# A change to a kernel

A Trainium2 kernel in Tile for eight cores. Each change is traced through the code before it is run; then its result is given, and at the end why.

## The inputs

From the reference program:

~~~python
kernel_name = 'mk_decoder_postln_d1_seqx_r8_509149'
~~~

The reference program's inputs, by name, type and shape, before any split over the cores:

~~~text
x: bfloat16 [4, 256, 256]
ctx_2048: bfloat16 [4, 256, 256]
mask_BxSxS2_ff0: bfloat16 [4, 256, 256]
L0_attn_Wqkv: bfloat16 [256, 2560]
L0_attn_Wo: bfloat16 [2048, 256]
L0_xattn_wq: bfloat16 [256, 256]
L0_xattn_bq: bfloat16 [256]
L0_xattn_wk: bfloat16 [256, 256]
L0_xattn_bk: bfloat16 [256]
L0_xattn_wv: bfloat16 [256, 256]
L0_xattn_bv: bfloat16 [256]
L0_xattn_wo: bfloat16 [256, 256]
L0_xattn_bo: bfloat16 [256]
L0_ffn_Wr: bfloat16 [16, 256]
L0_ffn_br: bfloat16 [16]
L0_ffn_W1: bfloat16 [1024, 256]
L0_ffn_W2: bfloat16 [256, 1024]
~~~

## The kernel

This version passes the check below.

~~~python
import numpy as np
import concourse.bass as bass
import concourse.tile as tile
from concourse import mybir
F32 = mybir.dt.float32
BF = mybir.dt.bfloat16
FH = mybir.dt.float16
ALU = mybir.AluOpType
ACTF = mybir.ActivationFunctionType
AX = mybir.AxisListType
MAGIC = 1536.0
NEG = -1.0e30
ORDER = ((3, 256), (0, 64), (1, 128), (2, 192))
def input_shard_spec():
    return {
        "x": (("core_a", "core_b"), None, None),
        "ctx_2048": (("core_a", "core_b"), None, None),
        "mask_BxSxS2_ff0": (("core_a", "core_b"), None, None),
    }
def _tables():
    d = 128
    inv = 1.0 / (10000.0 ** (np.arange(0, d, 2, dtype=np.float32) / d))
    ang = np.outer(np.arange(256, dtype=np.float32), inv).astype(np.float32)
    cos = np.concatenate([np.cos(ang), np.cos(ang)], axis=1).T
    sin = np.concatenate([np.sin(ang), np.sin(ang)], axis=1).T
    sgn = np.where(np.arange(128) < 64, 1.0, -1.0)[:, None].astype(np.float32)
    neg = -60000.0
    blobs = []
    for h in range(2):
        pos = 2 * np.arange(128) + h
        ms = []
        for b, n in ORDER:
            m = np.where(np.arange(n)[None, :] <= pos[b * 32:b * 32 + 32, None], 0.0, neg)
            ms.append(np.concatenate([m] * 4, axis=0))
        blobs.append(np.concatenate(ms, axis=1))
    tabh = np.stack(blobs).astype(np.float16)
    he = np.zeros((128, 2), np.float32)
    for i in range(128):
        he[i, (i // 16) % 2] = 1.0
    tabc = np.concatenate([cos, -sin * sgn, np.eye(128), he], axis=1).astype(np.float16)
    e16 = np.zeros((16, 1024), np.float16)
    for f in range(1024):
        e16[f // 64, f] = 1.0
    return np.ascontiguousarray(tabh), np.ascontiguousarray(tabc), e16
def kernel(tc, ins, outs):
    nc = tc.nc
    out = outs[0]
    tabh_np, tabc_np, e16_np = _tables()
    tabh_d = nc.inline_tensor(tabh_np, name="tabh")
    tabc_d = nc.inline_tensor(tabc_np, name="tabc")
    e16_d = nc.inline_tensor(e16_np, name="e16")
    x_d, ctx_d, mask_d = ins["x"], ins["ctx_2048"], ins["mask_BxSxS2_ff0"]
    with (
        tc.sbuf_pool(name="w", bufs=1) as wp,
        tc.sbuf_pool(name="r", bufs=4) as rp,
        tc.psum_pool(name="ps", bufs=1) as pp,
    ):
        cnt = [0]
        def W(shape, dt=FH, name=None):
            cnt[0] += 1
            return wp.tile(shape, dt, name=f"{name or 't'}_{cnt[0]}")
        NB = {"s": 3, "tp": 2, "mm": 2, "y": 1}
        class Pinned:
            def __init__(self, eng):
                self.eng = eng
            def __getattr__(self, name):
                f = getattr(self.eng, name)
                def call(*a, **k):
                    r = f(*a, **k)
                    tc.keep_in_program_order(r)
                    return r
                return call
        pe_, act, dve, pool = Pinned(nc.tensor), Pinned(nc.scalar), Pinned(nc.vector), Pinned(nc.gpsimd)
        def PS(tag, shape, dt=F32):
            cnt[0] += 1
            return pp.tile(shape, dt, name=f"{tag}_{cnt[0]}", tag=tag, bufs=NB[tag])
        cuts = (0, 16, 48, 80, 112, 128)
        evt = [W([128, 8, 256], BF, name=f"every{i}") for i in range(5)]
        evs = [evt[i][cuts[i]:cuts[i + 1]] for i in range(5)]
        wqkv_d = ins["L0_attn_Wqkv"].rearrange("(t p) n -> p t n", p=128)
        wqkv = W([128, 2, 2560], BF, name="wqkv")
        xT = W([128, 2, 256], BF, name="xT")
        nc.sync.dma_start_transpose(out=xT[:], in_=x_d[0, :, :])
        nc.scalar.dma_start(out=wqkv[:, :, 2048:2304], in_=wqkv_d[:, :, 2048:2304])
        tabc = W([128, tabc_np.shape[1]], name="tabc")
        nc.scalar.dma_start(out=tabc[:], in_=tabc_d[:, :])
        cosk, sink = tabc[:, 0:256], tabc[:, 256:512]
        ident = tabc[:, 512:640]
        nc.scalar.dma_start(out=wqkv[:, :, 0:512], in_=wqkv_d[:, :, 0:512])
        pid = nc.sync.partition_id()
        h = pid % 2
        cmask = W([128, 640], name="tabh")
        nc.sync.dma_start(out=cmask[:], in_=tabh_d[bass.ds(h, 1), :, :].rearrange("o p n -> p (o n)"))
        nc.scalar.dma_start(out=wqkv[:, :, 512:1024], in_=wqkv_d[:, :, 512:1024])
        nc.scalar.dma_start(out=wqkv[:, :, 2304:2560], in_=wqkv_d[:, :, 2304:2560])
        nc.sync.dma_start(out=wqkv[:, :, 1024:2048], in_=wqkv_d[:, :, 1024:2048])
        wo_a = W([128, 16, 256], BF, name="woa")
        nc.sync.dma_start(out=wo_a[:], in_=ins["L0_attn_Wo"].rearrange("(h p) n -> p h n", p=128))
        ctxT = W([128, 2, 256], BF, name="ctxT")
        wkT = W([128, 2, 256], BF, name="wkT")
        wvT = W([128, 2, 256], BF, name="wvT")
        w1T = W([128, 2, 1024], BF, name="w1T")
        w2T = W([128, 8, 256], BF, name="w2T")
        wrT = W([128, 2, 16], BF, name="wrT")
        nc.sync.dma_start_transpose(out=wrT[:], in_=ins["L0_ffn_Wr"][:, :])
        nc.sync.dma_start_transpose(out=ctxT[:], in_=ctx_d[0, :, :])
        nc.sync.dma_start_transpose(out=wkT[:], in_=ins["L0_xattn_wk"][:, :])
        nc.sync.dma_start_transpose(out=wvT[:], in_=ins["L0_xattn_wv"][:, :])
        nc.sync.dma_start_transpose(out=w1T[:], in_=ins["L0_ffn_W1"][:, :])
        nc.sync.dma_start_transpose(out=w2T[:], in_=ins["L0_ffn_W2"][:, :])
        maskt = W([128, 256], BF, name="maskt")
        nc.sync.dma_start(out=maskt[:].unsqueeze(1), in_=mask_d[0].rearrange("(i two) c -> i two c", two=2)[:, bass.ds(h, 1), :])
        peb = [W([128, 384], name="pe") for _ in range(4)]
        for p in range(4):
            pool.memset(peb[p][:], 0.0)
        wqn = W([128, 2, 256], BF, name="wqn")
        won = W([128, 2, 256], BF, name="won")
        bqk = W([128, 2, 2], BF, name="bqk")
        brow = W([1, 528], BF, name="brow")
        e16 = W([16, 1024], name="e16")
        pool.dma_start(out=wqn[:], in_=ins["L0_xattn_wq"].rearrange("(t p) n -> p t n", p=128))
        nc.sync.dma_start(out=bqk[:, 0, :], in_=ins["L0_xattn_bq"].rearrange("(t p) -> p t", p=128))
        nc.sync.dma_start(out=bqk[:, 1, :], in_=ins["L0_xattn_bk"].rearrange("(t p) -> p t", p=128))
        nc.sync.dma_start(out=won[:], in_=ins["L0_xattn_wo"].rearrange("(t p) n -> p t n", p=128))
        nc.sync.dma_start(out=brow[:, 0:256], in_=ins["L0_xattn_bv"].rearrange("(o n) -> o n", o=1))
        nc.sync.dma_start(out=brow[:, 256:512], in_=ins["L0_xattn_bo"].rearrange("(o n) -> o n", o=1))
        nc.sync.dma_start(out=brow[:, 512:528], in_=ins["L0_ffn_br"].rearrange("(o n) -> o n", o=1))
        nc.sync.dma_start(out=e16[:], in_=e16_d[:, :])
        ones = W([1, 128], name="ones")
        dve.memset(ones[:], 1.0)
        mhalf = W([128, 1], F32, name="mhalf")
        dve.memset(mhalf[:], -0.5)
        lnsts = W([128, 3, 9], F32, name="lnsts")
        dve.memset(lnsts[:], 0.0)
        dve.memset(lnsts[:, :, 8:9], 256 * 1e-5)
        scr = W([128, 1], F32, name="scr")
        act.activation(scr[:], mhalf[:], ACTF.Tanh)
        wz = W([128, 512], name="wz")
        dve.memset(wz[:], 0.0)
        def warm(n, rhs, lhs):
            wps = PS("mm", [128, 512])
            for _ in range(n):
                pe_.matmul(wps[:], lhsT=lhs, rhs=rhs, start=True, stop=True)
        warm(5, wz[:], wz[:, 0:128])
        def fill(n, ps, cols=512):
            for _ in range(n):
                pe_.matmul(ps[:, 0:cols], lhsT=wz[:, 0:128], rhs=wz[:, 0:cols], start=True, stop=True)
        vpid = nc.vector.partition_id()
        vh = vpid % 2
        xoT = W([128, 2, 128], BF, name="xoT")
        dve.tensor_copy(xoT[:].unsqueeze(2), xT[:].rearrange("p t (i two) -> p t two i", two=2)[:, :, bass.ds(vh, 1), :])
        csq = W([128, 2, 128], name="csq")
        tv = tabc[:, 0:512].rearrange("p (m i two) -> p m two i", m=2, two=2)
        dve.tensor_copy(csq[:, 0].unsqueeze(1), tv[:, 0, bass.ds(vh, 1), :])
        dve.tensor_scalar(csq[:, 1].unsqueeze(1), tv[:, 1, bass.ds(vh, 1), :], -1.0, None, ALU.mult)
        cosq, sinq = csq[:, 0], csq[:, 1]
        def k_mm(g):
            kp = PS("mm", [128, 2, 256])
            lo = 2048 + g * 128
            for t in range(2):
                pe_.matmul(kp[:, 0, :], lhsT=wqkv[:, t, lo:lo + 128], rhs=xT[:, t, :], start=(t == 0), stop=(t == 1))
            for s in range(2):
                for t in range(2):
                    pe_.matmul(kp[s * 64:s * 64 + 64, 1, :], lhsT=wqkv[:, t, lo + 64 - s * 64:lo + 128 - s * 64],
                               rhs=xT[:, t, :], start=(t == 0), stop=(t == 1))
            return kp
        kr = W([128, 2, 2, 256], name="kr")
        cs = tabc[:, 0:512].rearrange("p (m n) -> p m n", m=2)
        def k_rope(src, g):
            kt = W([128, 2, 256], name=f"kt{g}")
            dve.tensor_tensor(kt[:], src, cs, ALU.mult)
            return kt
        def k_add(eng, kt, g):
            eng.tensor_tensor(kr[:, 0, g], kt[:, 0], kt[:, 1], ALU.add)
            eng.tensor_tensor(kr[0:64, 1, g], kt[64:128, 0], kt[64:128, 1], ALU.add)
            eng.tensor_tensor(kr[64:128, 1, g], kt[0:64, 0], kt[0:64, 1], ALU.add)
        kp0 = k_mm(0)
        k_add(dve, k_rope(kp0[:], 0), 0)
        def wq_scale(wn, am=None):
            if am is None:
                am = W([128, 2], F32, name="wam")
                dve.tensor_reduce(am[:], wn[:], AX.X, ALU.max, apply_absolute_value=True)
            sc = W([128, 2], F32, name="wsc")
            dve.tensor_scalar(sc[:], am[:], 1.0 / 127.0, 1e-8, ALU.mult, ALU.max)
            iv = W([128, 2], F32, name="wiv")
            dve.reciprocal(iv[:], sc[:])
            return sc, iv
        def wq_clip(eng, wn, iv):
            a = W([128, 2, 256], name="wqa")
            b = W([128, 2, 256], name="wqb")
            for i in range(2):
                eng.tensor_scalar(a[:, i], wn[:, i], iv[:, i:i + 1], MAGIC, ALU.mult, ALU.add)
            for i in range(2):
                eng.tensor_scalar(b[:, i], a[:, i], MAGIC - 127.0, MAGIC + 127.0, ALU.max, ALU.min)
            return b
        qa = W([128, 4, 16, 32], name="qa")
        qb = W([128, 4, 16, 32], name="qb")
        cq = cosq.rearrange("p (b t) -> p b t", b=4).unsqueeze(1).to_broadcast([128, 4, 4, 32])
        sq = sinq.rearrange("p (b t) -> p b t", b=4).unsqueeze(1).to_broadcast([128, 4, 4, 32])
        def q_mm(c, tag):
            qps = PS(tag, [128, 4, 128])
            for j in range(4):
                hd = c * 4 + j
                for t in range(2):
                    pe_.matmul(qps[:, j, :], lhsT=wqkv[:, t, hd * 128:(hd + 1) * 128], rhs=xoT[:, t, :],
                               start=(t == 0), stop=(t == 1))
            return qps
        def q_evac(qps, c):
            qsb = W([128, 4, 128], name=f"qsb{c}")
            act.copy(qsb[:], qps[:])
            return qsb
        def q_rope(qsb, c):
            srcv = qsb[:].rearrange("p h (b t) -> p h b t", b=4)
            for q, tab in ((qa, cq), (qb, sq)):
                (pool if q is qb and c >= 1 else dve).tensor_tensor(q[:, :, c * 4:(c + 1) * 4, :].rearrange("p b h t -> p h b t"), srcv, tab, ALU.mult)
        q0 = q_mm(0, "s")
        qs0 = q_evac(q0, 0)
        q_rope(qs0, 0)
        q1 = q_mm(1, "s")
        qs1 = q_evac(q1, 1)
        kp1 = k_mm(1)
        q_rope(qs1, 1)
        kc1 = W([128, 2, 256], name="kc1")
        act.copy(kc1[:], kp1[:])
        SC = 0.08838834764831845 / 30.0
        outT = W([128, 16, 4, 32], name="outT")
        sums = W([128, 16], F32, name="sums")
        rinv = W([128, 16], F32, name="rinv")
        nmx = W([128, 16], F32, name="nmx")
        units = (((3, 0, 256), (0, 256, 64)), ((1, 0, 128), (2, 128, 192)))
        cofs = (0, 320)
        pTs = [W([128, 2, 3, 128], name="pT") for _ in range(4)]
        sp, pes, tpt = {}, {}, {}
        def S(p):
            if p > 7:
                return
            sps = sp[p] = PS("s", [128, 320])
            hq = p // 2
            for blk, lo, n in units[p % 2]:
                for m in range(2):
                    pe_.matmul(sps[:, lo:lo + n], lhsT=(qa, qb)[m][:, blk, 4 * hq:4 * hq + 4, :], rhs=kr[:, m, hq // 2, 0:n],
                               start=(m == 0), stop=(m == 1))
        def tanh(p):
            if p < 8:
                act.activation(sp[p][:], sp[p][:], ACTF.Tanh, scale=SC)
        def rowmax(p, i):
            if p > 7:
                return
            blk, lo, n = units[p % 2][i]
            co = cofs[p % 2] + lo
            k = 2 * p + i
            dve.tensor_tensor_reduce(out=sp[p][:, lo:lo + n], in0=sp[p][:, lo:lo + n], in1=cmask[:, co:co + n],
                                     scale=-30.0, scalar=3.0e38, op0=ALU.add, op1=ALU.min, accum_out=nmx[:, k:k + 1])
        def exp_(p):
            pes[p] = peb[p % 4]
            for i, (blk, lo, n) in enumerate(units[p % 2]):
                k = 2 * p + i
                act.activation(pes[p][:, lo:lo + n], sp[p][:, lo:lo + n], ACTF.Exp, scale=-1.0,
                               bias=nmx[:, k:k + 1], accum_out=sums[:, k:k + 1])
        def recip(p):
            dve.reciprocal(rinv[:, 2 * p:2 * p + 2], sums[:, 2 * p:2 * p + 2])
        def norm(p):
            for i, (blk, lo, n) in enumerate(units[p % 2]):
                k = 2 * p + i
                if p < 6:
                    pool.tensor_scalar(pes[p][:, lo:lo + n], pes[p][:, lo:lo + n], rinv[:, k:k + 1], 0.0, ALU.mult, ALU.add)
                else:
                    dve.tensor_scalar(pes[p][:, lo:lo + n], pes[p][:, lo:lo + n], rinv[:, k:k + 1], None, ALU.mult)
        chunks = (((3, 0), (3, 1), (0, 0)), ((1, 0), (2, 0), (2, 1)))
        def transp(p):
            tpt[p] = PS("tp", [128, 3, 128], FH)
            for i in range(3):
                pe_.transpose(tpt[p][:, i, :], pes[p][:, i * 128:(i + 1) * 128], ident)
        def evacP(p, cp=dve.tensor_copy):
            if p >= 0:
                cp(pTs[p // 2][:, p % 2], tpt[p][:])
        pvs = {}
        def pv(quad):
            g, pT = quad // 2, pTs[quad]
            o = pvs[quad] = PS("mm", [128, 4, 4, 32])
            for u in range(2):
                for i, (blk, kb) in enumerate(chunks[u]):
                    pe_.matmul(o[:, blk], lhsT=vsb[:, kb, g * 128:(g + 1) * 128], rhs=pT[:, u, i, :],
                               start=(kb == 0), stop=(kb == 1 or blk < 2))
        def pv_evac(quad):
            ov = outT[:, quad * 4:(quad + 1) * 4].rearrange("p h b t -> p b h t")
            (dve.tensor_copy if quad == 0 else act.copy)(ov, pvs[quad][:])
        yps = PS("y", [128, 256])
        def wo_mm(quad, i0=0, i1=4):
            for hd in range(quad * 4 + i0, quad * 4 + i1):
                pe_.matmul(yps[:], lhsT=outT[:, hd, :, :], rhs=wo_a[:, hd, :], start=(hd == 0), stop=(hd == 15))
                if hd == 0:
                    for t in range(2):
                        pe_.matmul(yps[:, t * 128:(t + 1) * 128], lhsT=xoT[:, t, :], rhs=ident, start=False, stop=False)
        S(0)
        S(1)
        tanh(0)
        kt1 = k_rope(kc1[:], 1)
        vps = PS("mm", [128, 2, 256])
        for kb in range(2):
            for t in range(2):
                pe_.matmul(vps[:, kb, :], lhsT=xT[:, t, kb * 128:(kb + 1) * 128], rhs=wqkv[:, t, 2304:2560],
                           start=(t == 0), stop=(t == 1))
        vsb = W([128, 2, 256], name="vsb")
        q2 = q_mm(2, "tp")
        rowmax(0, 0)
        rowmax(0, 1)
        S(2)
        q3 = q_mm(3, "tp")
        he = W([128, 2], F32, name="he")
        bk32 = W([128, 2], F32, name="bk32")
        for p in range(8):
            tanh(p + 1)
            if p == 0:
                act.copy(vsb[:], vps[:])
            exp_(p)
            if p == 0:
                qs2 = q_evac(q2, 2)
            if p == 1:
                qs3 = q_evac(q3, 3)
            if p < 7:
                rowmax(p + 1, 0)
                evacP(p - 2)
                rowmax(p + 1, 1)
                if p == 5:
                    pv_evac(0)
            if p == 0:
                k_add(dve, kt1, 1)
            if p == 7:
                evacP(5)
            recip(p)
            if p == 2:
                q_rope(qs3, 3)
            norm(p)
            if p == 2:
                scq, ivq = wq_scale(wqn, amq)
            if p == 0:
                q_rope(qs2, 2)
            if p == 1:
                amq = W([128, 2], F32, name="amq")
                dve.tensor_reduce(amq[:], wqn[:], AX.X, ALU.max, apply_absolute_value=True)
            if p == 2:
                pool.tensor_copy(he[:], tabc[:, 640:642])
            if p == 1:
                transp(0)
            S(p + 3)
            if p < 3:
                fill(3 if p == 0 else 2, yps, 256)
            if p == 5:
                sfill = PS("s", [128, 512])
            if p == 6:
                fill(1, sfill)
                wo_mm(0)
            if p > 1:
                transp(p - 1)
            if p in (3, 5):
                pv((p - 3) // 2)
            if p == 7:
                pv(2)
        pv_evac(1)
        pv_evac(2)
        bqw = wq_clip(pool, wqn, ivq)
        iq = W([128, 2, 256], name="iq")
        pool.tensor_scalar(iq[:], bqw[:], 1.0, -MAGIC, ALU.mult, ALU.add)
        pool.tensor_copy(bk32[:], bqk[:, 1, :])
        transp(7)
        evacP(6)
        evacP(7)
        wo_mm(1, 0, 2)
        o3 = outT[:, 12:16].rearrange("p h b t -> p b h t")
        pv3 = []
        def pv_half(u):
            o = PS("mm", [128, 2, 4, 32])
            pv3.append(o)
            for i, (blk, kb) in enumerate(chunks[u]):
                j = {0: 0, 3: 1, 1: 0, 2: 1}[blk]
                pe_.matmul(o[:, j], lhsT=vsb[:, kb, 128:256], rhs=pTs[3][:, u, i, :], start=(kb == 0), stop=(kb == 1 or blk < 2))
        pv_half(0)
        act.copy(o3[:, 0:4:3], pv3[0][:])
        wo_mm(1, 2, 3)
        pv_half(1)
        wo_mm(1, 3, 4)
        wo_mm(2)
        wam3 = W([128, 2], F32, name="wam")
        dve.tensor_reduce(wam3[:], won[:], AX.X, ALU.max, apply_absolute_value=True)
        dve.tensor_copy(o3[:, 1:3], pv3[1][:])
        sco, ivo = wq_scale(won, wam3)
        oso = W([128, 2], F32, name="oso")
        wo_mm(3)
        lnn = [0]
        def ln_stats(yp):
            st = lnsts[:, lnn[0], :]
            lnn[0] += 1
            dve.bn_stats(st[:, 0:6], yp)
            mv = W([128, 2], F32, name="lnmv")
            dve.bn_aggr(mv[:], st)
            rs = W([128, 1], F32, name="lnrs")
            pool.tensor_tensor(rs[:], mv[:, 1:2], mhalf[:], ALU.pow)
            return mv[:, 0:1], rs[:]
        def center(yp, mean):
            d = W([128, 256], F32, name="lnd")
            dve.tensor_scalar(d[:], yp, mean, None, ALU.subtract)
            return d
        def quant_apply(src, c, sc):
            a = W([128, 256], mybir.dt.int16, name="qA")
            dve.tensor_scalar(a[:], src, c, -127.0, ALU.mult, ALU.max)
            o = W([128, 256], name="qO")
            dve.tensor_scalar(o[:], a[:], 127.0, sc, ALU.min, ALU.mult)
            return o
        def tr_mm(src, n=2):
            ps = PS("tp", [128, n, 128], FH)
            for t in range(n):
                pe_.transpose(ps[:, t, :], src[:, t * 128:(t + 1) * 128], ident)
            return ps
        def tr_evac(ps):
            r = W([128, 2, 128], name="trT")
            dve.tensor_copy(r[:], ps[:])
            return r
        mean, rs1 = ln_stats(yps[:])
        d1 = center(yps[:], mean)
        am = W([128, 1], F32, name="am")
        dve.tensor_reduce(am[:], d1[:], AX.X, ALU.max, apply_absolute_value=True)
        rsE = W([128, 1], F32, name="rsE")
        pool.tensor_scalar(rsE[:], rs1, 1.0e8, 0.0, ALU.mult, ALU.add)
        ia = W([128, 1], F32, name="ia")
        dve.reciprocal(ia[:], am[:])
        amr = W([128, 1], F32, name="amr")
        pool.tensor_scalar(amr[:], am[:], rs1, 0.0, ALU.mult, ALU.add)
        sx = W([128, 1], F32, name="sx")
        pool.tensor_scalar(sx[:], amr[:], 1.0 / 127.0, 1e-8, ALU.mult, ALU.max)
        cx = W([128, 1], F32, name="cx")
        dve.tensor_scalar(cx[:], ia[:], 127.0, rsE[:], ALU.mult, ALU.min)
        xq = quant_apply(d1[:], cx[:], sx[:])
        dve.tensor_scalar(oso[:], sco[:], -MAGIC, None, ALU.mult)
        x1f = W([128, 256], F32, name="x1f")
        pool.tensor_scalar(x1f[:], d1[:], rs1, 0.0, ALU.mult, ALU.add)
        x1hi = W([128, 256], name="x1hi")
        pool.tensor_copy(x1hi[:], x1f[:])
        x1lo = W([128, 256], name="x1lo")
        pool.tensor_tensor(x1lo[:], x1f[:], x1hi[:], ALU.subtract)
        sq4 = W([128, 2], F32, name="sq4")
        bq4 = W([128, 2], F32, name="bq4")
        act.activation(sq4[:], scq[:], ACTF.Copy, scale=0.25)
        act.activation(bq4[:], bqk[:, 0, :], ACTF.Copy, scale=0.25)
        wqT = W([128, 2, 256], name="wqT")
        for t in range(2):
            ps = PS("tp", [128, 2, 128], FH)
            for oh in range(2):
                pe_.transpose(ps[:, oh, :], iq[:, oh, t * 128:(t + 1) * 128], ident)
            act.copy(wqT[:, t, :].rearrange("p (a b) -> p a b", a=2), ps[:])
        kd = W([128, 2, 2, 256], name="kd")
        bke = W([128, 2, 2], F32, name="bke")
        for j in range(2):
            act.activation(bke[:, j, :], he[:], ACTF.Copy, scale=bk32[:, j:j + 1])
        for j in range(2):
            kxp = PS("mm", [128, 256])
            for t in range(2):
                pe_.matmul(kxp[:], lhsT=wkT[:, t, j * 128:(j + 1) * 128], rhs=ctxT[:, t, :], start=(t == 0), stop=(t == 1))
            for e in range(2):
                act.activation(kd[:, j, e, :], kxp[:], ACTF.Identity, scale=he[:, e:e + 1], bias=bke[:, j, e:e + 1])
        vx = W([128, 2, 16, 17], name="vx")
        pool.memset(vx[:, :, :, 16:17], 1.0)
        for kb in range(2):
            vxp = PS("s", [128, 16, 16])
            for t in range(2):
                pe_.matmul(vxp[:], lhsT=ctxT[:, t, kb * 128:(kb + 1) * 128], rhs=wvT[:, t, :], start=(t == 0), stop=False)
            pe_.matmul(vxp[:], lhsT=ones[:], rhs=brow[:, 0:256], start=False, stop=True)
            act.copy(vx[:, kb, :, 0:16], vxp[:])
        xfill = PS("s", [128, 512])
        fill(4, xfill)
        xq_ps = tr_mm(xq)
        fill(1, xfill)
        xqT = tr_evac(xq_ps)
        qT = W([128, 2, 128], name="qT")
        for j in range(2):
            qp = PS("mm", [128, 128])
            for t in range(2):
                pe_.matmul(qp[:], lhsT=wqT[:, t, j * 128:(j + 1) * 128], rhs=xqT[:, t, :], start=(t == 0), stop=(t == 1))
            if j:
                dve.tensor_scalar(qT[:, j], qp[:], sq4[:, j:j + 1], bq4[:, j:j + 1], ALU.mult, ALU.add)
            else:
                act.activation(qT[:, j], qp[:], ACTF.Identity, scale=sq4[:, j:j + 1], bias=bq4[:, j:j + 1])
        fill(1, xfill)
        nmx2 = W([128, 16], F32, name="nmx2")
        opsb = PS("y", [128, 512])
        ops = opsb[:, 0:272].rearrange("p (h d) -> p h d", d=17)
        XACT = (1,)
        xs, xp, xt, xpt, xm = {}, {}, {}, {}, {}
        def xqk(p):
            j, r0 = p // 4, (p % 4) * 32
            if p == 0:
                xs[p] = [PS("s", [128, 256])[:] for e in range(2)]
            else:
                xt2 = PS("s", [128, 2, 256])
                xs[p] = [xt2[:, 0], xt2[:, 1]]
            if p == 0:
                for e in range(2):
                    pe_.matmul(xs[p][e], lhsT=qT[r0:r0 + 32, j], rhs=kd[r0:r0 + 32, j, e], start=True, stop=True)
            else:
                pe_.matmul(xt2[:], lhsT=qT[r0:r0 + 32, j], rhs=kd[r0:r0 + 32, j], start=True, stop=True)
        def xmax(p, e):
            k = 2 * p + e
            if e == 0:
                xm[p] = rp.tile([128, 2, 256], F32, name=f"xm{p}", tag="xm")
            dve.tensor_tensor_reduce(out=xm[p][:, e], in0=xs[p][e], in1=maskt[:], scale=-1.0, scalar=3.0e38,
                                     op0=ALU.add, op1=ALU.min, accum_out=nmx2[:, k:k + 1])
        def xevac(p):
            xpt[p] = rp.tile([128, 2, 2, 128], FH, name=f"xpt{p}", tag="xpt")
            if p in XACT:
                act.copy(xpt[p][:], xt[p][:])
            else:
                dve.tensor_copy(xpt[p][:], xt[p][:])
        ogrp = [(0, ops)]
        def osl(h0, n):
            g0, t = [g for g in ogrp if g[0] <= h0][-1]
            return t[:, h0 - g0:h0 - g0 + n, :]
        def xpv(p):
            if p in (5, 7):
                ogrp.append((2 * p, PS("tp", [128, 16, 17])))
            for e in range(2):
                hd = 2 * p + e
                for kb in range(2):
                    pe_.matmul(osl(hd, 1)[:, 0, :], lhsT=xpt[p][:, e, kb, :], rhs=vx[:, kb, hd, :], start=(kb == 0), stop=(kb == 1))
        xqk(0)
        xqk(1)
        fill(2, PS("mm", [128, 512]))
        xqk(2)
        rin2 = W([128, 16, 1], F32, name="rin2")
        hmx = W([128, 16], F32, name="hmx")
        def amh(h0, n):
            dve.reciprocal(rin2[:, h0:h0 + n], osl(h0, n)[:, :, 16:17])
            dve.tensor_reduce(hmx[:, h0:h0 + n], osl(h0, n)[:, :, 0:16], AX.X, ALU.max, apply_absolute_value=True)
        bow = wq_clip(pool, won, ivo)
        io = W([128, 2, 256], name="io")
        for i in range(2):
            pool.tensor_scalar(io[:, i], bow[:, i], sco[:, i:i + 1], oso[:, i:i + 1], ALU.mult, ALU.add)
        for i in range(5):
            pool.memset(evt[i][:, 0, 0:2], 0.0)
        for p in range(8):
            xp[p] = rp.tile([128, 2, 256], FH, name=f"xpe{p}", tag="xpe")
            for e in range(2):
                k = 2 * p + e
                xmax(p, e)
                if e == 0 and p >= 3 and p - 3 not in XACT:
                    xevac(p - 3)
                act.activation(xp[p][:, e], xm[p][:, e], ACTF.Exp, scale=-1.0, bias=nmx2[:, k:k + 1])
            if p >= 2 and p - 2 in XACT:
                xevac(p - 2)
            if p + 3 < 8:
                xqk(p + 3)
            if p == 5:
                wops = PS("s", [128, 2, 2, 128], FH)
            if p >= 3:
                xpv(p - 3)
            xt[p] = PS("tp" if p % 4 < 2 else "mm", [128, 2, 2, 128], FH)
            for e in range(2):
                for kb in range(2):
                    pe_.transpose(xt[p][:, e, kb, :], xp[p][:, e, kb * 128:(kb + 1) * 128], ident)
            if p == 5:
                for t in range(2):
                    for oh in range(2):
                        pe_.transpose(wops[:, t, oh, :], io[:, oh, t * 128:(t + 1) * 128], ident)
            for _ in range(2 if p < 4 else 1 if p < 6 else 0):
                pe_.matmul(opsb[:, 272:512], lhsT=wz[:, 0:128], rhs=wz[:, 0:240], start=True, stop=True)
        xevac(5)
        xpv(5)
        xevac(6)
        xpv(6)
        amh(0, 10)
        xevac(7)
        woT = W([128, 2, 256], name="woT")
        act.copy(woT[:].rearrange("p t (a b) -> p t a b", a=2), wops[:])
        ox = W([128, 256], F32, name="ox")
        def oxm(h0, n):
            dve.tensor_tensor(ox[:, h0 * 16:(h0 + n) * 16].rearrange("p (h d) -> p h d", d=16), osl(h0, n)[:, :, 0:16],
                              rin2[:, h0:h0 + n].to_broadcast([128, n, 16]), ALU.mult)
        amh(10, 4)
        oxm(0, 10)
        xpv(7)
        y2 = PS("mm", [128, 256])
        pe_.matmul(y2[:], lhsT=ones[:], rhs=brow[:, 256:512], start=True, stop=False)
        pe_.matmul(y2[:], lhsT=ident, rhs=x1hi[:], start=False, stop=False)
        pe_.matmul(y2[:], lhsT=ident, rhs=x1lo[:], start=False, stop=False)
        fill(4, PS("s", [128, 512]))
        act.activation(scr[:], xp[7][:, 1, 255:256], ACTF.Gelu)
        amh(14, 2)
        oxm(10, 4)
        am2 = W([128, 1], F32, name="am2")
        hms = W([128, 16], F32, name="hms")
        dve.tensor_tensor_reduce(out=hms[:], in0=hmx[:], in1=rin2[:, :, 0], scale=1.0, scalar=0.0,
                                 op0=ALU.mult, op1=ALU.max, accum_out=am2[:])
        oxm(14, 2)
        so = W([128, 1], F32, name="so")
        dve.tensor_scalar(so[:], am2[:], 1.0 / 127.0, 1e-8, ALU.mult, ALU.max)
        ioo = W([128, 1], F32, name="ioo")
        dve.reciprocal(ioo[:], so[:])
        oq = quant_apply(ox[:], ioo[:], so[:])
        oqT = tr_evac(tr_mm(oq))
        for t in range(2):
            pe_.matmul(y2[:], lhsT=oqT[:, t, :], rhs=woT[:, t, :], start=False, stop=(t == 1))
        fill(5, PS("s", [128, 512]))
        mean, rs2 = ln_stats(y2[:])
        d2 = center(y2[:], mean)
        x2hi = W([128, 256], name="x2hi")
        dve.tensor_scalar(x2hi[:], d2[:], rs2, None, ALU.mult)
        hps_ = tr_mm(x2hi)
        y3 = PS("mm", [128, 256])
        pe_.matmul(y3[:], lhsT=ident, rhs=x2hi[:], start=True, stop=False)
        x2lo = W([128, 256], name="x2lo")
        dve.scalar_tensor_tensor(x2lo[:], d2[:], rs2, x2hi[:], ALU.mult, ALU.subtract)
        x2hT = tr_evac(hps_)
        lps_ = tr_mm(x2lo)
        pe_.matmul(y3[:], lhsT=ident, rhs=x2lo[:], start=False, stop=False)
        hpss = []
        lps = PS("y", [128, 16])
        pe_.matmul(lps[:], lhsT=ones[:], rhs=brow[:, 512:528], start=True, stop=False)
        for t in range(2):
            pe_.matmul(lps[:], lhsT=x2hT[:, t, :], rhs=wrT[:, t, :], start=False, stop=False)
        def h_mm(q):
            hpss.append(PS("s" if q < 3 else "tp", [128, 2, 128]))
            for i in range(2):
                f = q * 2 + i
                for t in range(2):
                    pe_.matmul(hpss[q][:, i, :], lhsT=w1T[:, t, f * 128:(f + 1) * 128], rhs=x2hT[:, t, :],
                               start=(i == 0 and t == 0), stop=False)
        x2lT = tr_evac(lps_)
        h_mm(0)
        for t in range(2):
            pe_.matmul(lps[:], lhsT=x2lT[:, t, :], rhs=wrT[:, t, :], start=False, stop=(t == 1))
        h_mm(1)
        m8 = W([128, 8], F32, name="m8")
        dve.max(m8[:], lps[:])
        nm = W([128, 16], BF, name="nm")
        dve.tensor_scalar(nm[:], lps[:], m8[:, 3:4], NEG, ALU.is_lt, ALU.mult)
        h_mm(2)
        nmps = PS("mm", [16, 128])
        pe_.matmul(nmps[:], lhsT=nm[:], rhs=ident, start=True, stop=True)
        h_mm(3)
        nmT = W([16, 128], BF, name="nmT")
        dve.tensor_copy(nmT[:], nmps[:])
        gT = W([128, 8, 128], name="gT")
        for f in range(8):
            pe_.matmul(hpss[f // 2][:, f % 2, :], lhsT=e16[:, f * 128:(f + 1) * 128], rhs=nmT[:], start=False, stop=(f % 2 == 1))
        for f, n in ((0, 2), (2, 2), (4, 2), (6, 1), (7, 1)):
            act.activation(gT[:, f:f + n, :], hpss[f // 2][:, f % 2:f % 2 + n], ACTF.Gelu)
        for f in range(8):
            pe_.matmul(y3[:], lhsT=gT[:, f, :], rhs=w2T[:, f, :], start=False, stop=(f == 7))
        mean, rs3 = ln_stats(y3[:])
        d3 = center(y3[:], mean)
        x3 = W([128, 256], BF, name="x3")
        dve.tensor_scalar(x3[:], d3[:], rs3, None, ALU.mult)
        ov = out.rearrange("b (p two) c -> p b (two c)", two=2)
        with tc.collective(replica_groups=[list(range(8))], shared_outs=evs, sems=5) as cc:
            for i in range(5):
                cc.remote_dma_broadcast_einops(evs[i], x3[cuts[i]:cuts[i + 1], :], remote_sem=cc.sems[i], repeat="R p f -> S p R f")
            for i in range(5):
                cc.wait_inc(cc.sems[i], 16, acquire=[evs[i]])
        for i in range(5):
            (nc.sync, nc.scalar)[i % 2].dma_start(out=ov[cuts[i]:cuts[i + 1]], in_=evs[i].rearrange("p (b h) c -> p b (h c)", h=2))
~~~

## The check

Each version is built for the chip and then run in the instruction-level simulator with its race detector on. The run must end, and the outputs must be finite and agree with the reference within bounds. A version can fail by a data race, a semaphore race, a deadlock, NaN or inf, wrong values, a read of memory that it has not written, or a refusal by the build. The simulator fills memory that was never written with NaN and refuses most reads of bytes that still belong to an earlier tile. Tile gives a tile its slot at its first write; tiles of one tag take their slots in the order in which the code first writes them, while other ready work may be reordered; a deadlock over slots is found when the kernel is built.

## Change 1, to the kernel above

~~~diff
--- before.py
+++ after.py
@@ -38,17 +38,13 @@
     for i in range(128):
         he[i, (i // 16) % 2] = 1.0
     tabc = np.concatenate([cos, -sin * sgn, np.eye(128), he], axis=1).astype(np.float16)
-    e16 = np.zeros((16, 1024), np.float16)
-    for f in range(1024):
-        e16[f // 64, f] = 1.0
-    return np.ascontiguousarray(tabh), np.ascontiguousarray(tabc), e16
+    return np.ascontiguousarray(tabh), np.ascontiguousarray(tabc)
 def kernel(tc, ins, outs):
     nc = tc.nc
     out = outs[0]
-    tabh_np, tabc_np, e16_np = _tables()
+    tabh_np, tabc_np = _tables()
     tabh_d = nc.inline_tensor(tabh_np, name="tabh")
     tabc_d = nc.inline_tensor(tabc_np, name="tabc")
-    e16_d = nc.inline_tensor(e16_np, name="e16")
     x_d, ctx_d, mask_d = ins["x"], ins["ctx_2048"], ins["mask_BxSxS2_ff0"]
     with (
         tc.sbuf_pool(name="w", bufs=1) as wp,
@@ -117,7 +113,6 @@
         won = W([128, 2, 256], BF, name="won")
         bqk = W([128, 2, 2], BF, name="bqk")
         brow = W([1, 528], BF, name="brow")
-        e16 = W([16, 1024], name="e16")
         pool.dma_start(out=wqn[:], in_=ins["L0_xattn_wq"].rearrange("(t p) n -> p t n", p=128))
         nc.sync.dma_start(out=bqk[:, 0, :], in_=ins["L0_xattn_bq"].rearrange("(t p) -> p t", p=128))
         nc.sync.dma_start(out=bqk[:, 1, :], in_=ins["L0_xattn_bk"].rearrange("(t p) -> p t", p=128))
@@ -125,7 +120,6 @@
         nc.sync.dma_start(out=brow[:, 0:256], in_=ins["L0_xattn_bv"].rearrange("(o n) -> o n", o=1))
         nc.sync.dma_start(out=brow[:, 256:512], in_=ins["L0_xattn_bo"].rearrange("(o n) -> o n", o=1))
         nc.sync.dma_start(out=brow[:, 512:528], in_=ins["L0_ffn_br"].rearrange("(o n) -> o n", o=1))
-        nc.sync.dma_start(out=e16[:], in_=e16_d[:, :])
         ones = W([1, 128], name="ones")
         dve.memset(ones[:], 1.0)
         mhalf = W([128, 1], F32, name="mhalf")
@@ -633,14 +627,13 @@
         nm = W([128, 16], BF, name="nm")
         dve.tensor_scalar(nm[:], lps[:], m8[:, 3:4], NEG, ALU.is_lt, ALU.mult)
         h_mm(2)
-        nmps = PS("mm", [16, 128])
-        pe_.matmul(nmps[:], lhsT=nm[:], rhs=ident, start=True, stop=True)
         h_mm(3)
-        nmT = W([16, 128], BF, name="nmT")
-        dve.tensor_copy(nmT[:], nmps[:])
+        nme = W([128, 16, 64], BF, name="nme")
+        for b0, n in ((0, 4), (4, 12)):
+            dve.tensor_copy(nme[:, b0:b0 + n], nm[:, b0:b0 + n].unsqueeze(2).to_broadcast([128, n, 64]))
         gT = W([128, 8, 128], name="gT")
         for f in range(8):
-            pe_.matmul(hpss[f // 2][:, f % 2, :], lhsT=e16[:, f * 128:(f + 1) * 128], rhs=nmT[:], start=False, stop=(f % 2 == 1))
+            pe_.matmul(hpss[f // 2][:, f % 2, :], lhsT=nme[:, 2 * f:2 * f + 2, :], rhs=ident, start=False, stop=(f % 2 == 1))
         for f, n in ((0, 2), (2, 2), (4, 2), (6, 1), (7, 1)):
             act.activation(gT[:, f:f + n, :], hpss[f // 2][:, f % 2:f % 2 + n], ACTF.Gelu)
         for f in range(8):
~~~

### Trace

1. The diff, in order.
 - `_tables` loses the `e16` array and returns two values; `kernel` unpacks two.
 - The inline DRAM tensor `e16` goes.
 - The SBUF tile `e16` [16, 1024] FH goes, with its `nc.sync.dma_start`.
 - `nmps` (PSUM tag "mm", [16, 128]) and its PE matmul go, along with `nmT` and its DVE copy.
 - `nme` [128, 16, 64] BF is added in pool `w`, filled by two DVE copies over expert ranges 0..3 and 4..15.
 - The eight mask matmuls into `hpss[f // 2][:, f % 2, :]` now take `lhsT=nme[:, 2 * f:2 * f + 2, :]` and `rhs=ident`.

2. Names. `_tables` ends with `return np.ascontiguousarray(tabh), np.ascontiguousarray(tabc)` and the call is `tabh_np, tabc_np = _tables()`, so two values meet two names. The old uses of `e16` were the tile, the load and the lhsT; all three are in the diff. `e16_d` was used only by the load. `nmT` and `nmps` have no other reader. Nothing dangles.

3. Algebra of the mask. The old product was out[m, tok] += sum over k of e16[k, 128f+m] · nmT[k, tok], with e16 equal to 1 only at k = (128f+m)//64 = 2f + m//64, so it added nm[tok, 2f + m//64]. A matmul computes `lhsT.T @ rhs`. The new lhsT has 128 partitions (tokens) and columns m = 64a + c, a in 0..1, holding nm[token, 2f + a]. With identity as rhs the output at [m, tok] is nme[tok, 2f + m//64, m % 64] = nm[tok, 2f + m//64].
 - f=0: columns 0..63 give expert 0, columns 64..127 expert 1.
 - f=3: experts 6 and 7, feature rows 384..511; 384//64 = 6.
 - f=7: slice 14:16, the last two of 16 experts.
 The two formulas are equal. The orientation [feature, token] matches `h_mm`, whose lhsT is `w1T` columns and whose rhs is `x2hT`.

4. Could the large value spoil the sum? `nm` is `is_lt` times NEG, so each entry is about -1.0e30 in BF or a signed zero. Each output now sums 128 products, of which 127 are a value times 0 in `ident`. -1e30 times 0 is a zero, since -1e30 is finite in both bf16 and fp32; no inf times 0 arises. The one surviving term is nm itself. The old path formed the same products in `lhsT=nm[:], rhs=ident`, then rounded to BF without loss. Gelu receives the same numbers as before. No NaN comes from here.

5. Is `ident` really identity? `tabc[:, 512:640]` holds `np.eye(128)`: cos occupies 0..255, the sin part 256..511, then 128 columns of eye, then he at 640..641. Its load is a whole-tile DMA near the top, which Tile tracks. It is written and legal as [128, 128].

6. The fill of `nme`. Trip 1: b0=0, n=4, destination [128, 4, 64], source `nm[:, 0:4].unsqueeze(2)` = [128, 4, 1] broadcast to [128, 4, 64]. Trip 2: b0=4, n=12, experts 4..15. Together they cover 4 + 12 = 16 experts, so no column remains unwritten. Is a step-0 innermost source allowed? It is an ordinary access pattern on a read; for this copy only a repeated destination would be a concern, and the destination is dense. Source and destination are both BF in SBUF, both start at partition 0, and there is one tensor input. Element alignment for bf16 is 2 bytes; the second slice starts at 4·2 = 8 bytes in `nm` and 4·64·2 = 512 bytes in `nme`. The fast VectorE modes need unit step; a step of 0 merely affects the rate. The operand is legal.

7. RAW edges. Matmuls f=0 and f=1 read experts 0..3, written by trip 1. Matmuls f=2..7 read 4..15, written by trip 2. Is the DVE-to-DVE read of `nm` ordered? `nm` is one tracked tile, and Tile emits every semaphore, so the copies follow `dve.tensor_scalar(nm[:], ...)`. PE reads of `nme` likewise wait on DVE. All writes of `nme` precede its reads in the code, and a 1-buffer tile with a unique counted name has no earlier tenant to displace.

8. The lhsT shape: [128, 2, 64] is 128 contiguous columns, within the 128x128 stationary operand. Here the slice's two free dimensions form one contiguous run, so it is a single step/count pattern per partition. The moving operand is 128 columns; the output is 128 fp32 = 512 bytes inside one 2 KiB bank. Operand types are BF by FH, both 16-bit; the removed matmul paired `nm` and `ident` with exactly these types and positions.

9. PSUM accumulation. For q, `h_mm` issues start=True only at i=0, t=0, clearing the bank's bits; i=1, t=0 finds clear bits in columns 128..255 and overwrites, then adds. The Trainium skill's PSUM page states that a matmul without the first flag adds where bits are set. The mask matmuls use start=False after all four `h_mm` writes of their bank, and the bits are set on 128 partitions, so they add. Between them there is no other start=True in these banks: the removed `nmps` matmul lay in "mm", and q=0..2 use "s", q=3 "tp". The accumulated sums are intact.

10. Slots. Tag "mm" has 2: `y2`, then `y3`. `nmps` used to follow, taking the slot of `y2`; now none follows, so pressure falls. "tp" for `hpss[3]` needs the slot of `hps_`, whose reader `x2hT = tr_evac(hps_)` is earlier in DVE order than the mask work. "s" for q=0..2 reuses fill tiles with no outstanding reader. Is there a cycle in program order? PE: lps matmuls, h_mm(2), h_mm(3), then mask f=0 waits for DVE copy 1; DVE max waits only for lps, whose stop matmul comes before h_mm(1). No loop.

11. Bank conflicts. ACT's Gelu reads of `hpss` follow all eight mask matmuls in code, and any same-bank pair of two engines within a tensor is serialized by Tile. `yps`, `opsb` and `lps` in "y" are untouched.

12. Space and queue. Per partition, SBUF loses 2048 bytes (`e16`) and 256 (`nmT`), and gains 16·64·2 = 2048 (`nme`): net -256. The data of the removed load was read only by the mask matmuls. The collective, its semaphores and `x3` are unchanged.

13. Weighing. No fault survives. The riskiest new access is the broadcast expansion into `nme` read by `nme[:, 2 * f:2 * f + 2, :]`; it is closed by `for b0, n in ((0, 4), (4, 12))`, which covers all sixteen experts, and by the identity product reproducing `e16`'s f//64 mapping. The forecast is that the version passes.

Verdict before the run: it passes the check (chance of passing: 95 in 100).

### Result

The version passed the check.

## Why change 1 passed

A near version produced NaN or inf:

~~~text
concourse.bass_interp.WorkerFailure: Worker process crashed during simulation: 1 (exit code 1), 2 (exit code 1), 3 (exit code 1), 4 (exit code 1), 5 (exit code 1), 6 (exit code 1), 7 (exit code 1), 8 (exit code 1)
Worker 1 raised bass_rust.NonfiniteError: the PE array's copy of I-896's weights has 12992 nonfinite elements, 79.296875%
(The other workers' errors are in this exception's `raised`, and on stderr.)
~~~

From that version to this one:

~~~diff
--- before.py
+++ after.py
@@ -39,15 +39,11 @@
         he[i, (i // 16) % 2] = 1.0
     tabc = np.concatenate([cos, -sin * sgn, np.eye(128), he], axis=1).astype(np.float16)
-    e16 = np.zeros((16, 1024), np.float16)
-    for f in range(1024):
-        e16[f // 64, f] = 1.0
-    return np.ascontiguousarray(tabh), np.ascontiguousarray(tabc), e16
+    return np.ascontiguousarray(tabh), np.ascontiguousarray(tabc)
 def kernel(tc, ins, outs):
     nc = tc.nc
     out = outs[0]
-    tabh_np, tabc_np, e16_np = _tables()
+    tabh_np, tabc_np = _tables()
     tabh_d = nc.inline_tensor(tabh_np, name="tabh")
     tabc_d = nc.inline_tensor(tabc_np, name="tabc")
-    e16_d = nc.inline_tensor(e16_np, name="e16")
     x_d, ctx_d, mask_d = ins["x"], ins["ctx_2048"], ins["mask_BxSxS2_ff0"]
     with (
@@ -118,5 +114,4 @@
         bqk = W([128, 2, 2], BF, name="bqk")
         brow = W([1, 528], BF, name="brow")
-        e16 = W([16, 1024], name="e16")
         pool.dma_start(out=wqn[:], in_=ins["L0_xattn_wq"].rearrange("(t p) n -> p t n", p=128))
         nc.sync.dma_start(out=bqk[:, 0, :], in_=ins["L0_xattn_bq"].rearrange("(t p) -> p t", p=128))
@@ -126,5 +121,4 @@
         nc.sync.dma_start(out=brow[:, 256:512], in_=ins["L0_xattn_bo"].rearrange("(o n) -> o n", o=1))
         nc.sync.dma_start(out=brow[:, 512:528], in_=ins["L0_ffn_br"].rearrange("(o n) -> o n", o=1))
-        nc.sync.dma_start(out=e16[:], in_=e16_d[:, :])
         ones = W([1, 128], name="ones")
         dve.memset(ones[:], 1.0)
@@ -635,5 +629,5 @@
         h_mm(2)
         h_mm(3)
-        nme = W([128, 16, 64], name="nme")
+        nme = W([128, 16, 64], BF, name="nme")
         for b0, n in ((0, 4), (4, 12)):
             dve.tensor_copy(nme[:, b0:b0 + n], nm[:, b0:b0 + n].unsqueeze(2).to_broadcast([128, n, 64]))
~~~

The place where this change could most easily have broken is the number format of the expanded mask. `dve.tensor_scalar(nm[:], lps[:], m8[:, 3:4], NEG, ALU.is_lt, ALU.mult)` writes `NEG = -1.0e30` for each rejected expert. The helper's default is `dt=FH`, fp16, whose range ends near 65504; `BF` has fp32's exponent range. `nme = W([128, 16, 64], BF, name="nme")` therefore keeps the copies finite.

In the near version `nme = W([128, 16, 64], name="nme")` took the fp16 default. The copy from `nm` then overflowed, and the simulator refused the PE weights: 12992 nonfinite elements, 79.296875% of 128 × 128 = 16384. That is 203 × 64, which fits 203 of 256 token and expert pairs rejected and repeated 64 times. The message gives only I-896; that it is a mask matmul loading `nme` fits this count and the diff, whose other lines only drop `e16` and its load, which no matmul of either version reads.

The deciding rule, the fp16 range, is the format's; the dtype comes from the code and the nonfinite refusal from the message. With finite weights, each product with an off-diagonal zero of `ident` is zero, and one mask value survives per output. Whether a chip's conversion gives infinity or saturates is not run.

The trace in hindsight. Step 4 decided it: it asked about inf times 0 and closed on -1e30 being finite in bf16; step 6 noted that source and destination are both BF. Neither mentioned that the default of `W` is fp16, and step 13 ranked coverage of the experts as the main risk instead.

Step 10 is false where it says "s" for q=0..2 "reuses fill tiles": after `wops` that tag gets only two fill tiles, so at most two of its three slots can come from them. `wops` was read by `act.copy` into `woT`, before the `y2` matmuls that use `woT`, so no wait cycle follows.

Step 6 is too broad where it says that the fast VectorE modes need unit step: the modes that pack two 16-bit elements do, while the plain two-port mode does not. Only the rate turns on this.

The pass agrees with steps 3 and 9 on the mask product and its accumulation.

To carry over. When a mask built from a huge constant such as -1.0e30 is copied into a new tile before a matmul, check the dtype that the tile helper gives by default, since an fp16 copy overflowed here where bf16 did not.
